# A change to a kernel

A Trainium2 kernel in raw Bass. Each change is traced through the code before it is run; then its result is given, and at the end why.

## The inputs

From the reference program:

~~~python
kernel_name = 'mk_decoder_preln_d1_seqx_r4_3ad1a2'
~~~

The reference program's inputs, by name, type and shape:

~~~text
x: float32 [4, 1024, 256]
ctx_1024: float32 [4, 77, 256]
mask_BxSxS2_ik1: int32 [4, 1024, 77]
L0_attn_Wq: float32 [256, 256]
L0_attn_bq: float32 [256]
L0_attn_Wk: float32 [256, 64]
L0_attn_bk: float32 [64]
L0_attn_Wv: float32 [256, 64]
L0_attn_bv: float32 [64]
L0_attn_Wo: float32 [256, 256]
L0_attn_bo: float32 [256]
L0_xattn_Wq: float32 [16, 256, 64]
L0_xattn_Wk: float32 [16, 256, 64]
L0_xattn_Wv: float32 [16, 256, 64]
L0_xattn_Wo: float32 [1024, 256]
L0_ffn_ln_scale: float32 [256]
L0_ffn_ln_bias: float32 [256]
L0_ffn_gate_w: float32 [8, 256]
L0_ffn_Wg: float32 [8, 256, 512]
L0_ffn_Wu: float32 [8, 256, 512]
L0_ffn_Wd: float32 [8, 512, 256]
L0_ffn_sWg: float32 [256, 512]
L0_ffn_sWu: float32 [256, 512]
L0_ffn_sWd: float32 [512, 256]
~~~

## The kernel

This version passes the check below. Parts that the changes do not touch are left out, as marked.

~~~python
import math
import concourse.bass as bass
from concourse import mybir
from contextlib import ExitStack
F32 = mybir.dt.float32
F32R = mybir.dt.float32r
BF16 = mybir.dt.bfloat16
I32 = mybir.dt.int32
U32 = mybir.dt.uint32
ALU = mybir.AluOpType
ACT = mybir.ActivationFunctionType
AX = mybir.AxisListType
P = 128
D = 256
# ... lines 15 to 18 left out
NT = B * TB
PRODUCTS = [(0, 0), (0, 1), (1, 0)]
# ... lines 21 to 28 left out
NE = 8
TOP = 2
NTM = (TOP * B * S + NE * (P - 1)) // P
# ... lines 32 to 37 left out
HALF = 512
# ... lines 39 to 45 left out
def at(i, per, plus):
    return i * per + plus
def peeled(i, below):
    return isinstance(i, int) and i < below
def staggered(eng, n, lags, step):
    depth = max(lags) + 1
    low = depth + 1 + (depth + 1) % 2
    for s in range(low):
        step(lambda lag, s=s: (s - lag, (s - lag) % 2) if 0 <= s - lag < n else None)
    if low < n:
        with eng.Fori(low // 2, n // 2) as j:
            for e in range(2):
                step(lambda lag, j=j, e=e: (j * 2 + (e - lag), (e - lag) % 2))
    for s in range(n, n + depth - 1):
        step(lambda lag, s=s: (s - lag, (s - lag) % 2) if 0 <= s - lag < n else None)
# ... lines 61 to 73 left out
    X, ident, VA, q_parts, k_parts = T["X"], T["ident"], T["VA"], T["q_parts"], T["k_parts"]
    with ExitStack() as ctx:
        def sb(name, shape, dt=F32):
            return ctx.enter_context(nc.sbuf_tensor(name, shape, dt))
        def sem(name):
            return ctx.enter_context(nc.semaphore(name))
# ... lines 80 to 92 left out
        psT = ctx.enter_context(nc.psum_tensor("psT", [P, 2, HALF], F32))
# ... lines 94 to 112 left out
        stored = [sem("stored_even"), sem("stored_odd")]
# ... lines 114 to 116 left out
        block = ctx.enter_context(nc.Block())
# ... lines 118 to 155 left out
            def step(quad):
                if t := quad(0):
                    i, e = t
                    pool.wait_ge(veps_done, at(i, 1, 1))
                    pool.tensor_tensor(rstd[:, e, :], var_eps[:, e, :], neg_half[:, :], ALU.pow).then_inc(rstd_done, 1)
                    pool.wait_ge(rstd_done, at(i, 1, 1))
                    if isinstance(i, int) and i in (1, 2):
                        top = (i - 1) * ROWS
                        pool.memset(T["KS"].bitcast(F32)[top + 2 * HD:top + ROWS, :, :], 1.0).then_inc(consts, 1)
                        pool.wait_ge(consts, 5 + i)
# ... lines 166 to 291 left out
        def sb(name, shape, dt=F32):
            return ctx.enter_context(nc.sbuf_tensor(name, shape, dt))
        def sem(name):
            return ctx.enter_context(nc.semaphore(name))
# ... lines 296 to 317 left out
        exp_done = sem("exp_done")
# ... lines 319 to 321 left out
        block = ctx.enter_context(nc.Block())
# ... lines 323 to 335 left out
            def load(i, slot):
                if not (isinstance(i, int) and i < SLOTS):
                    sp.wait_ge(pv_done, count(i, NC, -NC * (SLOTS - 1)))
                load_group(sp, T, i, slot)
# ... lines 340 to 488 left out
EARLY_TILES = 24
# ... lines 490 to 500 left out
    X, OU, ident = T["X"], T["OU"], T["ident"]
    with ExitStack() as ctx:
        def sb(name, shape, dt=F32):
            return ctx.enter_context(nc.sbuf_tensor(name, shape, dt))
        def sem(name):
            return ctx.enter_context(nc.semaphore(name))
# ... lines 507 to 513 left out
        psU = ctx.enter_context(nc.psum_tensor("psU", [P, 2, HALF], F32))
        psY = ctx.enter_context(nc.psum_tensor("psY", [P, 2, HALF], F32))
        w_in = sem("so_w_in")
# ... lines 517 to 523 left out
        y_done = sem("so_y_done")
        x_added = sem("so_x_added")
        block = ctx.enter_context(nc.Block())
        @block.sync
        def _(sp):
            sp.dma_start(wo[:, :, :], T["Wo"].rearrange("(k p) n -> p k n", p=P)).then_inc(w_in, 16)
            sp.dma_start(bo[:, :], T["bo"].rearrange("(a n) -> a n", a=1).to_broadcast([P, D])).then_inc(w_in, 16)
            def load(i, e):
                if not peeled(i, 2):
                    sp.wait_ge(rows_done, at(i, 1, -1))
                sp.dma_start(OT[:, e, :, :], OU[:, :, bass.ds(i * P, P)]).then_inc(sums_in[e], 16)
            load(0, 0)
            load(1, 1)
            with sp.Fori(1, NT // 2) as j:
                load(j * 2, 0)
                load(j * 2 + 1, 1)
            for e in range(2):
                sp.wait_ge(sums_in[e], 16 * (NT // 2))
        @block.gpsimd
        def _(pool):
            pool.wait_ge(w_in, 32)
            with pool.Fori(0, NT) as i:
                pool.tensor_tensor(X[:, i, :], X[:, i, :], bo[:, :], ALU.add).then_inc(bias_added, 1)
                pool.wait_ge(bias_added, at(i, 1, 1))
# ... lines 548 to 598 left out
        def _(act):
            def copy(i, e):
                act.wait_ge(turned, at(i, 1, 1))
                if not peeled(i, 2):
                    act.wait_ge(y_done, at(i, 1, -1))
                act.activation(ONT[:, e, :, :], psU[:, e, 0:D].rearrange("p (k n) -> p k n", k=KD), ACT.Copy).then_inc(turned_in, 1)
            copy(0, 0)
            copy(1, 1)
            with act.Fori(1, NT // 2) as j:
                copy(j * 2, 0)
                copy(j * 2 + 1, 1)
def phase_context(nc, T):
    ident, MX, VO, mx_kept, mx_in = T["ident"], T["MX"], T["VO"], T["mx_kept"], T["mx_in"]
    ORDER = [2, 3, 0, 1]
    with ExitStack() as ctx:
        def sb(name, shape, dt=F32):
            return ctx.enter_context(nc.sbuf_tensor(name, shape, dt))
        def sem(name):
            return ctx.enter_context(nc.semaphore(name))
# ... lines 618 to 625 left out
        psT = ctx.enter_context(nc.psum_tensor("psTc", [P, 1, HALF], F32))
# ... lines 627 to 639 left out
        block = ctx.enter_context(nc.Block())
# ... lines 641 to 673 left out
        def _(pool):
            pool.memset(VZ[:, :, :], 0.0).then_inc(cleared, 1)
# ... lines 676 to 786 left out
def phase_cross(nc, T):
    X, XF, LG, ident, MX, VO = T["X"], T["XF"], T["LG"], T["ident"], T["MX"], T["VO"]
    mx_kept, mx_in = T["mx_kept"], T["mx_in"]
    with ExitStack() as ctx:
        def sb(name, shape, dt=F32):
            return ctx.enter_context(nc.sbuf_tensor(name, shape, dt))
        def sem(name):
            return ctx.enter_context(nc.semaphore(name))
# ... lines 795 to 820 left out
        psY = ctx.enter_context(nc.psum_tensor("psYx", [P, 1, HALF], F32))
        L_LN, L_XT, L_S, L_SM, L_E, L_Y, L_XF, L_XR, L_RT, L_LM, L_LG = LAGS = range(11)
# ... lines 823 to 827 left out
        w_in = sem("n_w_in")
        shared_in, shared_high, shared_low, kept = sem("x_shared_in"), sem("x_shared_high"), sem("x_shared_low"), sem("x_kept")
# ... lines 830 to 846 left out
        exp_done = sem("x_exp_done")
# ... lines 848 to 851 left out
        y_done, y_in = sem("x_y_done"), sem("x_y_in")
        block = ctx.enter_context(nc.Block())
# ... lines 854 to 858 left out
        def _(sp):
# ... lines 860 to 864 left out
            def load(i):
                if i >= 2:
                    sp.wait_ge(s_in, 3 * (i - 2) + 3)
                sp.dma_start(mask[:, i % 2, :], mk[i, :, :]).then_inc(mask_in[i % 2], 16)
# ... lines 869 to 872 left out
            def keep(i):
                sp.wait_ge(xf_done, i + 1)
                sp.dma_start(T["xf_rows"][i * P:(i + 1) * P, :], XF[:, i, :]).then_inc(kept, 16)
                if i >= EARLY_TILES:
                    sp.dma_start(T["acc"][i * P:(i + 1) * P, :], X[:, i, :]).then_inc(kept, 16)
# ... lines 878 to 890 left out
        def _(pool):
            pool.memset(neg_half[:, :], -0.5).then_inc(const, 1)
# ... lines 893 to 902 stand in the diff
                    if not peeled(i, 2):
                        pool.wait_ge(exp_done, at(i, XH, -XH))
# ... lines 905 to 907 left out
                if t := tile(L_LN):
                    i, e = t
# ... lines 910 to 915 stand in the diff
                        pool.wait_ge(n_veps_done[n], at(i, 1, 1))
                        pool.tensor_tensor(n_rstd[:, n, e:e + 1], n_var_eps[:, n, e:e + 1], neg_half[:, :], ALU.pow).then_inc(n_rstd_done[n], 1)
                        pool.wait_ge(n_rstd_done[n], at(i, 1, 1))
            staggered(pool, NT, LAGS, step)
        @block.tensor
        def _(pe):
            def step(tile):
                def scores(banks):
                    if t := tile(L_S):
# ... lines 925 to 927 left out
                        for n in banks:
                            first, heads = SBANKS[n]
# ... lines 930 to 991 left out
        def _(dve):
# ... lines 993 to 1008 left out
            def add_eps(n, t):
                i, e = t
                _, _, source, source_done, out, done = norm(n, e)
                dve.wait_ge(source_done, at(i, 1, 1))
                dve.tensor_scalar(out, source[:, 1:2], LN_EPS, None, ALU.add).then_inc(done, 1)
            def step(tile):
# ... lines 1015 to 1085 left out
                if t := tile(L_LN):
# ... lines 1087 to 1090 left out
                    dve.tensor_scalar(xn[:, e, :], X[:, i, :], mean_var[:, e, 0:1], rstd[:, e:e + 1],
                                      ALU.subtract, ALU.mult).then_inc(xn_done, 1)
                if t := tile(L_XF):
                    aggregate(1, t)
                    add_eps(1, t)
# ... lines 1096 to 1104 stand in the diff
                        i, e = t
                        act.wait_ge(neg_done, at(i, 1, 1))
                        if heads[0] == 0 and not peeled(i, 2):
# ... lines 1108 to 1132 left out
                if t := tile(L_XT):
                    i, e = t
                    act.wait_ge(xt_done, at(i, 1, 1))
# ... lines 1136 to 1141 stand in the diff
KF = FI // P
TOPK_EPS = 1e-5
LATE = NT - EARLY_TILES
def tile_semaphores(stack, nc):
    return [stack.enter_context(nc.semaphore(f"tile_{name}")) for name in (
        "t_done", "t_high", "t_in", "g_done", "u_done", "silu_done", "h_done", "ht_done", "ht_high", "ht_in", "y_done", "y_in")]
def shared_places(nc, T):
    offset = (nc.sbuf_usable_end - 24 * 1024) // 32 * 32
    T["shared_from"] = offset
    T["shared_split"], T["shared_raw"] = [], []
    for name, shape in (("swg", [P, KD, FI]), ("swu", [P, KD, FI]), ("swd", [P, KF, D])):
        size = 4 * shape[1] * shape[2]
        high = nc.alloc_sbuf_tensor_at(f"{name}_high", shape, F32R, offset=offset)
        low = nc.alloc_sbuf_tensor_at(f"{name}_low", shape, F32R, offset=offset + size)
        T["shared_raw"].append(nc.alloc_sbuf_tensor_at(f"{name}_raw", shape, F32, offset=offset + size))
        T["shared_split"].append((high, low))
        offset += 2 * size
def expert_places(nc, T):
    T["split"] = []
    for weight, tokens in (("WG", "X"), ("WU", "XF")):
# ... lines 1162 to 1272 stand in the diff
            return ctx.enter_context(nc.semaphore(name))
        place = [T["place"]["WD"]]
        def sb(name, shape, dt=F32):
            t = nc.alloc_sbuf_tensor_at(name, shape, dt, offset=place[0])
            place[0] += -(-4 * math.prod(shape[1:]) // 32) * 32
            return t
        A3 = [P, NT, NE]
        top = sb("r_top", [P, NT])
        ex = sb("r_ex", A3)
# ... lines 1282 to 1290 left out
        before = sb("r_before", [P, P])
# ... lines 1292 to 1302 left out
        expert = sb("r_expert", [P, NTM])
# ... lines 1304 to 1310 left out
        max_off = sem("r_max_off")
        exp_done = sem("r_exp_done")
        chosen_done = sem("r_chosen_done")
        counted = sem("r_counted")
        slots_done = sem("r_slots_done")
        spare_set = sem("r_spare_set")
        scattered = sem("r_scattered")
        slots_in = sem("r_slots_in")
# ... lines 1319 to 1325 stand in the diff
            return ap.rearrange("p (a e) -> p a e", a=1).to_broadcast(A3)
        def route(dve):
# ... lines 1328 to 1394 left out
            link(dve.tensor_scalar(expert[:, :], tile_no[:, :], ends[:, c, 0:1], None, ALU.is_ge))
            for x in range(1, NE - 1):
# ... lines 1397 to 1453 stand in the diff
            pool.wait_ge(const, 1)
# ... lines 1455 to 1470 left out
            rows = slot_rows.rearrange("(p t) c -> p t c", p=P)
# ... lines 1472 to 1484 left out
        def _(pe):
            tensor(pe)
# ... lines 1487 to 1499 stand in the diff
        def sem(name):
            return ctx.enter_context(nc.semaphore(name))
# ... lines 1502 to 1508 stand in the diff
        psU = ctx.enter_context(nc.psum_tensor("m_psU", [P, 2, HALF], F32))
# ... lines 1510 to 1521 stand in the diff
                if i >= 2:
                    pool.wait_ge(t_done, base + i - 1)
                pool.indirect_dma_start(out=xt[:, i % 2, :], out_offset=None, in_=xf_rows,
                                        in_offset=bass.IndirectOffsetOnAxis(ap=tokens[:, i:i + 1], axis=0)).then_inc(x_in[i % 2], 16)
            def add(i):
                pool.wait_ge(y_in, base + i + 1)
                if i:
                    pool.wait_ge(added, 16 * i)
                pool.indirect_dma_start(out=acc, out_offset=bass.IndirectOffsetOnAxis(ap=tokens[:, i:i + 1], axis=0),
                                        in_=yt[:, i % 2, :], in_offset=None, compute_op=ALU.add).then_inc(added, 16)
            gather(0)
            for i in range(NTM + 2):
                if i + 1 < NTM:
                    gather(i + 1)
# ... lines 1536 to 1549 stand in the diff
                    if not peeled(i, 1):
                        pe.wait_ge(ht_in, at(i, 1, base))
                    for k in range(KF):
                        mm = pe.transpose(psH[:, 0, k * P:(k + 1) * P], SG[:, e, k * P:(k + 1) * P], ident[:, :])
                    mm.then_inc(ht_done, 1)
# ... lines 1555 to 1571 stand in the diff
                        mm = pe.transpose(psT[:, 0, k * P:(k + 1) * P], xt[:, e, k * P:(k + 1) * P], ident[:, :])
                    mm.then_inc(t_done, 1)
                if t := tile(2):
                    i, e = t
                    pe.wait_ge(ht_in, at(i, 1, base + 1))
# ... lines 1577 to 1588 stand in the diff
                    dve.tensor_tensor(xT[1][:, e, :, :], psT[:, 0, 0:D].rearrange("p (k n) -> p k n", n=P), xT[0][:, e, :, :],
                                      ALU.subtract).then_inc(t_in, 1)
                if t := tile(1):
                    i, e = t
                    dve.wait_ge(silu_done, at(i, 1, base + 1))
                    dve.wait_ge(u_done, at(i, 1, base + 1))
                    dve.tensor_tensor(SG[:, e, :], psU[:, e, :], SG[:, e, :], ALU.mult).then_inc(h_done, 1)
# ... lines 1596 to 1605 stand in the diff
                if t := tile(2):
                    i, e = t
# ... lines 1608 to 1614 stand in the diff
                    if not peeled(i, 2):
                        act.wait_ge(ht_done, at(i, 1, base - 1))
                    act.activation(SG[:, e, :], psG[:, e, :], ACT.Silu).then_inc(silu_done, 1)
                if t := tile(0):
                    i, e = t
                    act.wait_ge(t_done, at(i, 1, base + 1))
# ... lines 1621 to 1674 stand in the diff
            return nc.dram_tensor(name, shape, dt, kind="Internal").ap()
        T["place"] = {}
        def sb(stack, name, shape, dt=F32):
            T["place"][name] = -(-nc.sbuf_base // 32) * 32
            T[name] = stack.enter_context(nc.sbuf_tensor(name, shape, dt))
# ... lines 1680 to 1686 left out
        T["mx_in"] = ctx.enter_context(nc.semaphore("mx_in"))
        T["waited_dve"] = ctx.enter_context(nc.semaphore("waited_dve"))
        T["waited_pool"] = ctx.enter_context(nc.semaphore("waited_pool"))
        sb(ctx, "X", [P, NT, D])
        sb(ctx, "ident", [P, P])
# ... lines 1692 to 1701 left out
        sb(ctx, "XF", [P, NT, D])
        sb(ctx, "LG", [P, NT, NE])
        with ExitStack() as cross:
            T["MX"] = [cross.enter_context(nc.sbuf_tensor(f"MX_{part}", [P, 2, KD, XH * SC], F32R)) for part in ("high", "low")]
            sb(cross, "VO", [P, B, NPK, D])
            phase_context(nc, T)
# ... lines 1708 to 1713 stand in the diff
            sb(experts, "tile_expert", [P, NTM], I32)
            sb(experts, "WG", [P, NE, KD, FI])
            sb(experts, "WU", [P, NE, KD, FI])
            sb(experts, "WD", [P, NE, KF, D])
# ... lines 1718 to 1724 stand in the diff
    from concourse.bass_utils import run_bass_kernel_spmd
    def rows(name):
# ... lines 1727 to 1750 left out
    T = {name: nc.dram_tensor(f"in_{name}", a.shape, mybir.dt.from_np(a.dtype), kind="ExternalInput").ap()
         for name, a in arrays.items()}
# ... lines 1753 to 1756 left out
~~~

## The check

Each version is built for the chip and then run in the instruction-level simulator with its race detector on. The run must end, and the outputs must be finite and agree with the reference within bounds. A version can fail by a data race, a semaphore race, a deadlock, NaN or inf, wrong values, a read of memory that it has not written, or a refusal by the build. The simulator fills memory that was never written with NaN and refuses most reads of bytes that still belong to an earlier tile.

## Change 1, to the kernel above

~~~diff
--- before.py
+++ after.py
@@ -893,10 +893,6 @@
             pool.wait_ge(const, 1)
             pool.memset(PX[:, :, XH * SC:NPK * P], 0.0).then_inc(const, 1)
             pool.wait_ge(const, 2)
-            for n, (high, low) in enumerate(T["shared_split"]):
-                pool.wait_ge(shared_high, n + 1)
-                pool.tensor_tensor(low[:, :, :], T["shared_raw"][n][:, :, :], high[:, :, :], ALU.subtract).then_inc(shared_low, 1)
-                pool.wait_ge(shared_low, n + 1)
             def step(tile):
                 if t := tile(L_S):
                     i, e = t
@@ -910,6 +906,12 @@
                     pool.wait_ge(veps_done, at(i, 1, 1))
                     pool.tensor_tensor(rstd[:, e:e + 1], var_eps[:, e:e + 1], neg_half[:, :], ALU.pow).then_inc(rstd_done, 1)
                     pool.wait_ge(rstd_done, at(i, 1, 1))
+                if (t := tile(L_E)) and isinstance(t[0], int) and t[0] < len(T["shared_split"]):
+                    n = t[0]
+                    high, low = T["shared_split"][n]
+                    pool.wait_ge(shared_high, n + 1)
+                    pool.tensor_tensor(low[:, :, :], T["shared_raw"][n][:, :, :], high[:, :, :], ALU.subtract).then_inc(shared_low, 1)
+                    pool.wait_ge(shared_low, n + 1)
                 for n, lag in enumerate((L_Y, L_XF)):
                     if t := tile(lag):
                         i, e = t
@@ -1096,9 +1098,6 @@
             staggered(dve, NT, LAGS, step)
         @block.scalar
         def _(act):
-            act.wait_ge(shared_in, 16 * 3)
-            for n, (high, low) in enumerate(T["shared_split"]):
-                act.activation(high[:, :, :], T["shared_raw"][n][:, :, :], ACT.Copy).then_inc(shared_high, 1)
             def step(tile):
                 def exps(heads):
                     if t := tile(L_SM):
@@ -1136,6 +1135,10 @@
                     if not peeled(i, 2):
                         act.wait_ge(s_done, at(i, 3, -3))
                     act.activation(xnT[0][:, e, :, :], psX[:, 0, 0:D].rearrange("p (k n) -> p k n", n=P), ACT.Copy).then_inc(xt_high, 1)
+                if (t := tile(L_S)) and isinstance(t[0], int) and t[0] < len(T["shared_split"]):
+                    n = t[0]
+                    act.wait_ge(shared_in, 16 * 3)
+                    act.activation(T["shared_split"][n][0][:, :, :], T["shared_raw"][n][:, :, :], ACT.Copy).then_inc(shared_high, 1)
                 exps(range(EARLY, XH))
             staggered(act, NT, LAGS, step)
 FI = 512
@@ -1162,111 +1165,119 @@
         high, low = (nc.alloc_sbuf_tensor_at(f"m_{place}_split", [P, NE, KD, FI], F32R, offset=T["place"][place])
                      for place in (tokens, weight))
         T["split"].append((T[weight], high, low))
-def shared_tiles(nc, ctx, T, tag, n, base, high_base, x_of, x_ready, beside, result):
+STRAIGHT = 14
+LOOPED = 6
+SPLIT_AT = {8: 6, 10: 7}
+LOAD_ORDER = [6, 7, 0, 1, 2, 3, 4, 5]
+def stepped(eng, n, straight, step, beside):
+    for s in range(straight):
+        step(lambda lag, s=s: (s - lag, (s - lag) % 2) if s >= lag else None)
+        beside(eng, s)
+    with eng.Fori(straight // 2, n // 2) as j:
+        for e in range(2):
+            step(lambda lag, j=j, e=e: (j * 2 + (e - lag), (e - lag) % 2))
+        beside(eng, j)
+    for s in (n, n + 1):
+        step(lambda lag, s=s: (s - lag, (s - lag) % 2) if s - lag < n else None)
+def shared_tiles(nc, ctx, T, xt, x_in, beside, result):
     ident = T["ident"]
     wg, wu, wd = T["shared_split"]
     def sb(name, shape, dt=F32):
-        return ctx.enter_context(nc.sbuf_tensor(f"{tag}_{name}", shape, dt))
+        return ctx.enter_context(nc.sbuf_tensor(f"e_{name}", shape, dt))
     def psum(name, banks):
-        return ctx.enter_context(nc.psum_tensor(f"{tag}_{name}", [P, banks, HALF], F32))
+        return ctx.enter_context(nc.psum_tensor(f"e_{name}", [P, banks, HALF], F32))
     xfT = [sb(f"xfT{part}", [P, 2, KD, P], F32R) for part in range(2)]
     SG = sb("silu", [P, 2, FI])
     HT = [sb(f"hT{part}", [P, 2, KF, P], F32R) for part in range(2)]
     psG, psU, psT, psH, psY = psum("psG", 2), psum("psU", 2), psum("psT", 1), psum("psH", 1), psum("psY", 1)
     t_done, t_high, t_in, g_done, u_done, silu_done, h_done, ht_done, ht_high, ht_in, y_done, y_in = T["tile_sems"]
-    steps = n + 2
     def tensor(pe):
-        for s in range(steps):
-            beside["tensor"](pe, s)
-            i = s - 2
-            if 0 <= i < n:
-                pe.wait_ge(h_done, base + i + 1)
-                if i:
-                    pe.wait_ge(ht_in, base + i)
+        def step(tile):
+            if t := tile(2):
+                i, e = t
+                pe.wait_ge(h_done, at(i, 1, 1))
+                if not peeled(i, 1):
+                    pe.wait_ge(ht_in, at(i, 1, 0))
                 for k in range(KF):
-                    mm = pe.transpose(psH[:, 0, k * P:(k + 1) * P], SG[:, i % 2, k * P:(k + 1) * P], ident[:, :])
+                    mm = pe.transpose(psH[:, 0, k * P:(k + 1) * P], SG[:, e, k * P:(k + 1) * P], ident[:, :])
                 mm.then_inc(ht_done, 1)
-            i = s - 1
-            if 0 <= i < n:
-                pe.wait_ge(t_in, base + i + 1)
+            if t := tile(1):
+                i, e = t
+                pe.wait_ge(t_in, at(i, 1, 1))
                 for w, bank, done, read in ((wg, psG, g_done, silu_done), (wu, psU, u_done, h_done)):
-                    if i >= 2:
-                        pe.wait_ge(read, base + i - 1)
+                    if not peeled(i, 2):
+                        pe.wait_ge(read, at(i, 1, -1))
                     for k in range(KD):
                         for a, b in PRODUCTS:
-                            mm = pe.matmul(bank[:, i % 2, :], xfT[a][:, i % 2, k, :], w[b][:, k, :], start=(k == 0 and (a, b) == PRODUCTS[0]),
+                            mm = pe.matmul(bank[:, e, :], xfT[a][:, e, k, :], w[b][:, k, :], start=(k == 0 and (a, b) == PRODUCTS[0]),
                                            stop=(k == KD - 1 and (a, b) == PRODUCTS[-1]))
                     mm.then_inc(done, 1)
-            i = s
-            if i < n:
-                x_ready(pe, i)
-                if i:
-                    pe.wait_ge(t_in, base + i)
+            if t := tile(0):
+                i, e = t
+                pe.wait_ge(x_in[e], at(i - e, 8, 16))
+                if not peeled(i, 1):
+                    pe.wait_ge(t_in, at(i, 1, 0))
                 for k in range(KD):
-                    mm = pe.transpose(psT[:, 0, k * P:(k + 1) * P], x_of(i)[:, k * P:(k + 1) * P], ident[:, :])
+                    mm = pe.transpose(psT[:, 0, k * P:(k + 1) * P], xt[:, e, k * P:(k + 1) * P], ident[:, :])
                 mm.then_inc(t_done, 1)
-            i = s - 2
-            if 0 <= i < n:
-                pe.wait_ge(ht_in, base + i + 1)
-                if i:
-                    pe.wait_ge(y_in, base + i)
+            if t := tile(2):
+                i, e = t
+                pe.wait_ge(ht_in, at(i, 1, 1))
+                if not peeled(i, 1):
+                    pe.wait_ge(y_in, at(i, 1, 0))
                 for k in range(KF):
                     for a, b in PRODUCTS:
-                        mm = pe.matmul(psY[:, 0, 0:D], HT[a][:, i % 2, k, :], wd[b][:, k, :], start=(k == 0 and (a, b) == PRODUCTS[0]),
+                        mm = pe.matmul(psY[:, 0, 0:D], HT[a][:, e, k, :], wd[b][:, k, :], start=(k == 0 and (a, b) == PRODUCTS[0]),
                                        stop=(k == KF - 1 and (a, b) == PRODUCTS[-1]))
                 mm.then_inc(y_done, 1)
+        stepped(pe, EARLY_TILES, STRAIGHT, step, beside["tensor"])
     def vector(dve):
-        for s in range(steps):
-            i = s - 2
-            if 0 <= i < n:
-                dve.wait_ge(ht_high, high_base + i + 1)
-                dve.tensor_tensor(HT[1][:, i % 2, :, :], psH[:, 0, :].rearrange("p (k n) -> p k n", n=P), HT[0][:, i % 2, :, :],
+        def step(tile):
+            if t := tile(2):
+                i, e = t
+                dve.wait_ge(ht_high, at(i, 1, 1))
+                dve.tensor_tensor(HT[1][:, e, :, :], psH[:, 0, :].rearrange("p (k n) -> p k n", n=P), HT[0][:, e, :, :],
                                   ALU.subtract).then_inc(ht_in, 1)
-            i = s
-            if i < n:
-                dve.wait_ge(t_high, base + i + 1)
-                dve.tensor_tensor(xfT[1][:, i % 2, :, :], psT[:, 0, 0:D].rearrange("p (k n) -> p k n", n=P), xfT[0][:, i % 2, :, :],
+            if t := tile(0):
+                i, e = t
+                dve.wait_ge(t_high, at(i, 1, 1))
+                dve.tensor_tensor(xfT[1][:, e, :, :], psT[:, 0, 0:D].rearrange("p (k n) -> p k n", n=P), xfT[0][:, e, :, :],
                                   ALU.subtract).then_inc(t_in, 1)
-            i = s - 1
-            if 0 <= i < n:
-                dve.wait_ge(silu_done, base + i + 1)
-                dve.wait_ge(u_done, base + i + 1)
-                dve.tensor_tensor(SG[:, i % 2, :], psU[:, i % 2, :], SG[:, i % 2, :], ALU.mult).then_inc(h_done, 1)
-            i = s - 2
-            if 0 <= i < n:
-                dve.wait_ge(y_done, base + i + 1)
+            if t := tile(1):
+                i, e = t
+                dve.wait_ge(silu_done, at(i, 1, 1))
+                dve.wait_ge(u_done, at(i, 1, 1))
+                dve.tensor_tensor(SG[:, e, :], psU[:, e, :], SG[:, e, :], ALU.mult).then_inc(h_done, 1)
+            if t := tile(2):
+                i, e = t
+                dve.wait_ge(y_done, at(i, 1, 1))
                 result(dve, i, psY[:, 0, 0:D]).then_inc(y_in, 1)
-            beside["vector"](dve, s)
-        beside["vector"](dve, steps)
+        stepped(dve, EARLY_TILES, STRAIGHT, step, beside["vector"])
     def scalar(act):
-        for s in range(steps):
-            i = s - 2
-            if 0 <= i < n:
-                act.wait_ge(ht_done, base + i + 1)
-                if i >= 2:
-                    act.wait_ge(y_done, base + i - 1)
-                act.activation(HT[0][:, i % 2, :, :], psH[:, 0, :].rearrange("p (k n) -> p k n", n=P), ACT.Copy).then_inc(ht_high, 1)
-            i = s - 1
-            if 0 <= i < n:
-                act.wait_ge(g_done, base + i + 1)
-                if i >= 2:
-                    act.wait_ge(ht_done, base + i - 1)
-                act.activation(SG[:, i % 2, :], psG[:, i % 2, :], ACT.Silu).then_inc(silu_done, 1)
-            i = s
-            if i < n:
-                act.wait_ge(t_done, base + i + 1)
-                if i >= 2:
-                    act.wait_ge(u_done, base + i - 1)
-                act.activation(xfT[0][:, i % 2, :, :], psT[:, 0, 0:D].rearrange("p (k n) -> p k n", n=P), ACT.Copy).then_inc(t_high, 1)
-            beside["scalar"](act, s)
-        beside["scalar"](act, steps)
+        def step(tile):
+            if t := tile(2):
+                i, e = t
+                act.wait_ge(ht_done, at(i, 1, 1))
+                if not peeled(i, 2):
+                    act.wait_ge(y_done, at(i, 1, -1))
+                act.activation(HT[0][:, e, :, :], psH[:, 0, :].rearrange("p (k n) -> p k n", n=P), ACT.Copy).then_inc(ht_high, 1)
+            if t := tile(1):
+                i, e = t
+                act.wait_ge(g_done, at(i, 1, 1))
+                if not peeled(i, 2):
+                    act.wait_ge(ht_done, at(i, 1, -1))
+                act.activation(SG[:, e, :], psG[:, e, :], ACT.Silu).then_inc(silu_done, 1)
+            if t := tile(0):
+                i, e = t
+                act.wait_ge(t_done, at(i, 1, 1))
+                if not peeled(i, 2):
+                    act.wait_ge(u_done, at(i, 1, -1))
+                act.activation(xfT[0][:, e, :, :], psT[:, 0, 0:D].rearrange("p (k n) -> p k n", n=P), ACT.Copy).then_inc(t_high, 1)
+        stepped(act, EARLY_TILES, STRAIGHT, step, beside["scalar"])
     return tensor, vector, scalar
-SPLIT_ORDER = [7, 6, 0, 1, 2, 3, 4, 5]
-def split_step(x):
-    return min(max(10 + 2 * SPLIT_ORDER.index(x), 4 * x + 7 if 4 * x < EARLY_TILES else 0), EARLY_TILES + 2)
 def phase_early(nc, T):
     X, XF, LG, tile_expert, slots, tokens = T["X"], T["XF"], T["LG"], T["tile_expert"], T["slots"], T["tokens"]
-    acc, slot_rows = T["acc"], T["slot_rows"]
+    slot_rows, acc_t = T["slot_rows"], T["acc"].rearrange("(t p) d -> t p d", p=P)
     t_done, y_in = T["tile_sems"][0], T["tile_sems"][-1]
     with ExitStack() as ctx:
         def sem(name):
@@ -1319,7 +1330,7 @@
         w_in = [sem(f"m_w_in_{q}") for q in range(NE // 2)]
         wd_in = sem("m_wd_in")
         w_high, w_low = sem("m_w_high"), sem("m_w_low")
-        kept = [sem(f"e_kept_{q}") for q in range(EARLY_TILES // 4)]
+        kept = sem("e_kept")
         def over_e(ap):
             return ap.rearrange("p (t a) -> p t a", a=1).to_broadcast(A3)
         def over_t(ap):
@@ -1397,57 +1408,89 @@
                 link(dve.scalar_tensor_tensor(expert[:, :], tile_no[:, :], ends[:, c, x:x + 1], expert[:, :], ALU.is_ge, ALU.add))
             dve.tensor_copy(tile_expert[:, :], expert[:, :]).then_inc(slots_done, 1)
         chain = route(nc.vector)
+        def split_high(act, x, n):
+            for w, high, low in T["split"]:
+                act.activation(high[:, bass.ds(x, 1), :, :], w[:, bass.ds(x, 1), :, :], ACT.Copy).then_inc(w_high, 1)
+        def split_low(dve, x, n):
+            for m, (w, high, low) in enumerate(T["split"]):
+                dve.wait_ge(w_high, at(n, 2, m + 1))
+                dve.tensor_tensor(low[:, bass.ds(x, 1), :, :], w[:, bass.ds(x, 1), :, :], high[:, bass.ds(x, 1), :, :],
+                                  ALU.subtract).then_inc(w_low, 1)
+        def place_free(act, x):
+            act.wait_ge(kept, at(x, 64, 64))
+            act.wait_ge(t_done, at(x, 4, 4))
         def vector_beside(dve, s):
-            next(chain, None)
-            for x in SPLIT_ORDER:
-                if split_step(x) == s:
-                    for n, (w, high, low) in enumerate(T["split"]):
-                        dve.wait_ge(w_high, 2 * SPLIT_ORDER.index(x) + n + 1)
-                        dve.tensor_tensor(low[:, x, :, :], w[:, x, :, :], high[:, x, :, :], ALU.subtract).then_inc(w_low, 1)
+            if isinstance(s, int):
+                next(chain, None)
+                if s in SPLIT_AT:
+                    split_low(dve, SPLIT_AT[s], SPLIT_AT[s] - LOOPED)
+            else:
+                split_low(dve, s - STRAIGHT // 2, s - STRAIGHT // 2 + NE - LOOPED)
         def scalar_beside(act, s):
-            if s == 0:
-                act.wait_ge(max_off, 1)
-                act.activation(ex[:, :, :], ex[:, :, :], ACT.Exp).then_inc(exp_done, 1)
-            for x in SPLIT_ORDER:
-                if split_step(x) == s:
-                    act.wait_ge(w_in[SPLIT_ORDER.index(x) // 2], 64)
-                    if 4 * x < EARLY_TILES:
-                        act.wait_ge(kept[x], 16 * 4)
-                        act.wait_ge(t_done, 4 * x + 4)
-                    for w, high, low in T["split"]:
-                        act.activation(high[:, x, :, :], w[:, x, :, :], ACT.Copy).then_inc(w_high, 1)
+            if isinstance(s, int):
+                if s == 0:
+                    act.wait_ge(max_off, 1)
+                    act.activation(ex[:, :, :], ex[:, :, :], ACT.Exp).then_inc(exp_done, 1)
+                if s in SPLIT_AT:
+                    if s == min(SPLIT_AT):
+                        for pair_in in w_in:
+                            act.wait_ge(pair_in, 64)
+                    split_high(act, SPLIT_AT[s], SPLIT_AT[s] - LOOPED)
+            else:
+                place_free(act, s - STRAIGHT // 2)
+                split_high(act, s - STRAIGHT // 2, s - STRAIGHT // 2 + NE - LOOPED)
         def tensor_beside(pe, s):
-            if s == 6:
+            if isinstance(s, int) and s == 4:
                 pe.wait_ge(const, 2)
                 pe.wait_ge(chosen_done, 1)
                 flat = both[:, :, :].rearrange("p t e -> p (t e)")
                 pe.matmul(ps[:, 0, :, :].rearrange("p t e -> p (t e)"), before[:, :], flat, start=True, stop=True)
                 pe.matmul(ps[:, 1, :, :].rearrange("p t e -> p (t e)"), ones[:, :], flat, start=True, stop=True).then_inc(counted, 1)
         def add_to_x(dve, i, y):
-            return dve.tensor_tensor(X[:, i, :], y, X[:, i, :], ALU.add)
+            return dve.tensor_tensor(X[:, bass.ds(i, 1), :], y.rearrange("p (a n) -> p a n", a=1), X[:, bass.ds(i, 1), :], ALU.add)
+        xt = ctx.enter_context(nc.sbuf_tensor("e_x", [P, 2, D], F32))
+        x_in = T["x_in"]
         tensor, vector, scalar = shared_tiles(
-            nc, ctx, T, "e", EARLY_TILES, 0, 0, lambda i: XF[:, i, :], lambda pe, i: None,
-            {"tensor": tensor_beside, "vector": vector_beside, "scalar": scalar_beside}, add_to_x)
+            nc, ctx, T, xt, x_in, {"tensor": tensor_beside, "vector": vector_beside, "scalar": scalar_beside}, add_to_x)
         assert nc.sbuf_base <= T["shared_from"]
         block = ctx.enter_context(nc.Block())
         @block.sync
         def _(sp):
-            for x in SPLIT_ORDER:
+            def load(i, e):
+                sp.dma_start(xt[:, e, :], XF[:, bass.ds(i, 1), :]).then_inc(x_in[e], 16)
+            def keep(i):
+                sp.wait_ge(y_in, at(i, 1, 1))
+                sp.dma_start(acc_t[bass.ds(i, 1), :, :], X[:, bass.ds(i, 1), :]).then_inc(kept, 16)
+            load(0, 0)
+            load(1, 1)
+            for n, x in enumerate(LOAD_ORDER):
                 for name in ("Wg", "Wu"):
-                    sp.dma_start(T[name.upper()][:, x, :, :], T[name][x, :, :].rearrange("(k p) n -> p k n", p=P)).then_inc(w_in[SPLIT_ORDER.index(x) // 2], 16)
-            for i in range(EARLY_TILES):
-                if i == EARLY_TILES - 2:
-                    sp.wait_ge(slots_in, 16)
-                    sp.wait_ge(slots_done, 2)
-                    for x in range(NE):
-                        sp.dma_start(T["WD"][:, x, :, :], T["Wd"][x, :, :].rearrange("(k p) n -> p k n", p=P)).then_inc(wd_in, 16)
-                sp.wait_ge(y_in, i + 1)
-                sp.dma_start(acc[i * P:(i + 1) * P, :], X[:, i, :]).then_inc(kept[i // 4], 16)
-            for pair_in in w_in:
-                sp.wait_ge(pair_in, 64)
+                    sp.dma_start(T[name.upper()][:, x, :, :], T[name][x, :, :].rearrange("(k p) n -> p k n", p=P)).then_inc(w_in[n // 2], 16)
+            def pair(j):
+                sp.wait_ge(t_done, at(j, 2, 2))
+                load(j * 2 + 2, 0)
+                if not peeled(j, 2):
+                    sp.wait_ge(kept, at(j, 32, -32))
+                load(j * 2 + 3, 1)
+                if not peeled(j, 1):
+                    keep(j * 2 - 2)
+                    keep(j * 2 - 1)
+            pair(0)
+            pair(1)
+            with sp.Fori(2, EARLY_TILES // 2 - 1) as j:
+                pair(j)
+            sp.wait_ge(slots_in, 16)
+            sp.wait_ge(slots_done, 2)
+            for x in range(NE):
+                sp.dma_start(T["WD"][:, x, :, :], T["Wd"][x, :, :].rearrange("(k p) n -> p k n", p=P)).then_inc(wd_in, 16)
+            for i in range(EARLY_TILES - 4, EARLY_TILES):
+                keep(i)
+                if i % 2:
+                    sp.wait_ge(kept, 16 * i + 16)
             sp.wait_ge(wd_in, 16 * NE)
-            for stored in kept:
-                sp.wait_ge(stored, 16 * 4)
+            sp.wait_ge(kept, 16 * EARLY_TILES)
+            for e in range(2):
+                sp.wait_ge(x_in[e], 8 * EARLY_TILES)
         @block.gpsimd
         def _(pool):
             pool.memset(ones[:, :], 1.0).then_inc(const, 1)
@@ -1487,13 +1530,18 @@
         @block.vector
         def _(dve):
             vector(dve)
+            split_low(dve, LOOPED - 1, NE - 1)
             dve.wait_ge(slots_done, 2)
         @block.scalar
         def _(act):
             scalar(act)
+            place_free(act, LOOPED - 1)
+            split_high(act, LOOPED - 1, NE - 1)
 def phase_experts(nc, T):
     ident, WD, tile_expert, slots, tokens = (T[k] for k in ("ident", "WD", "tile_expert", "slots", "tokens"))
     xf_rows, acc = T["xf_rows"], T["acc"]
+    out = T["out"].rearrange("b s d -> (b s) d")
+    first = EARLY_TILES * P
     with ExitStack() as ctx:
         def sb(name, shape, dt=F32):
             return ctx.enter_context(nc.sbuf_tensor(name, shape, dt))
@@ -1502,7 +1550,9 @@
         xt = sb("m_x", [P, 2, D])
         xT = [sb(f"m_xT{part}", [P, 2, KD, P], F32R) for part in range(2)]
         SG = sb("m_silu", [P, 2, FI])
+        ht_place = -(-nc.sbuf_base // 32) * 32
         HT = sb("m_hT", [P, 2, KF, P])
+        HL = [nc.alloc_sbuf_tensor_at("m_hT_high", [P, 2, KF, P], F32R, offset=ht_place), sb("m_hT_low", [P, 2, KF, P], F32R)]
         yt = sb("m_y", [P, 2, D])
         assert nc.sbuf_base <= T["shared_from"]
         psG = ctx.enter_context(nc.psum_tensor("m_psG", [P, 2, HALF], F32))
@@ -1510,12 +1560,54 @@
         psT = ctx.enter_context(nc.psum_tensor("m_psT", [P, 1, HALF], F32))
         psH = ctx.enter_context(nc.psum_tensor("m_psH", [P, 1, HALF], F32))
         psY = ctx.enter_context(nc.psum_tensor("m_psY", [P, 2, HALF], F32))
-        x_in = [sem("m_x_even"), sem("m_x_odd")]
-        t_done, t_high, t_in, g_done, u_done, silu_done, h_done, ht_done, _, ht_in, y_done, y_in = T["tile_sems"]
+        x_in = T["x_in"]
+        t_done, t_high, t_in, g_done, u_done, silu_done, h_done, ht_done, ht_high, ht_in, y_done, y_in = T["tile_sems"]
         base = EARLY_TILES
+        N = NTM + LATE
         added = sem("m_added")
+        acc_in = [sem("m_acc_even"), sem("m_acc_odd")]
+        stored = [sem("m_stored_even"), sem("m_stored_odd")]
+        copied = sem("m_copied")
         block = ctx.enter_context(nc.Block())
-        SPLIT = T["split"]
+        SPLIT, SHARED = T["split"], T["shared_split"]
+        def late(i):
+            return isinstance(i, int) and i >= NTM
+        def steps(eng, step):
+            for s in range(4):
+                step(lambda lag, s=s: (s - lag, (s - lag) % 2) if s >= lag else None)
+            with eng.Fori(2, NTM // 2) as j:
+                for e in range(2):
+                    step(lambda lag, j=j, e=e: (j * 2 + (e - lag), (e - lag) % 2))
+            for s in range(NTM, N + 2):
+                step(lambda lag, s=s: (s - lag, (s - lag) % 2) if s - lag < N else None)
+        @block.sync
+        def _(sp):
+            def load(i):
+                sp.wait_ge(t_done, base + i - 1)
+                sp.dma_start(xt[:, i % 2, :], xf_rows[first + (i - NTM) * P:first + (i - NTM + 1) * P, :]).then_inc(x_in[i % 2], 16)
+            def load_sum(i):
+                if i >= NTM + 2:
+                    sp.wait_ge(stored[i % 2], 16 * ((i - NTM) // 2))
+                sp.dma_start(yt[:, i % 2, :], acc[first + (i - NTM) * P:first + (i - NTM + 1) * P, :]).then_inc(acc_in[i % 2], 16)
+            def store(i):
+                sp.wait_ge(y_in, base + i + 1)
+                sp.dma_start(out[first + (i - NTM) * P:first + (i - NTM + 1) * P, :], yt[:, i % 2, :]).then_inc(stored[i % 2], 16)
+            for i in range(NTM, NTM + 3):
+                load(i)
+            sp.wait_ge(added, 16 * NTM)
+            load_sum(NTM)
+            load_sum(NTM + 1)
+            sp.dma_start(out[0:first, :].rearrange("(p r) d -> p (r d)", p=P),
+                         acc[0:first, :].rearrange("(p r) d -> p (r d)", p=P)).then_inc(copied, 16)
+            for i in range(NTM, N):
+                if i + 3 < N:
+                    load(i + 3)
+                store(i)
+                if i + 2 < N:
+                    load_sum(i + 2)
+            sp.wait_ge(copied, 16)
+            for e in range(2):
+                sp.wait_ge(stored[e], 16 * (LATE // 2))
         @block.gpsimd
         def _(pool):
             def gather(i):
@@ -1536,14 +1628,12 @@
                 if i >= 2:
                     add(i - 2)
             pool.wait_ge(added, 16 * NTM)
-            for e in range(2):
-                pool.wait_ge(x_in[e], 16 * (NTM // 2))
         @block.tensor
         def _(pe):
             def expert_of(i):
                 return pe.value_load(tile_expert[0:1, bass.ds(i, 1)], min_val=0, max_val=NE - 1)
             def step(tile):
-                expert = {lag: expert_of(tile(lag)[0]) for lag in (1, 2) if tile(lag)}
+                expert = {lag: expert_of(tile(lag)[0]) for lag in (1, 2) if tile(lag) and not late(tile(lag)[0])}
                 if t := tile(2):
                     i, e = t
                     pe.wait_ge(h_done, at(i, 1, base + 1))
@@ -1555,17 +1645,18 @@
                 if t := tile(1):
                     i, e = t
                     pe.wait_ge(t_in, at(i, 1, base + 1))
-                    for (_, *w), bank, done, read in ((SPLIT[0], psG, g_done, silu_done), (SPLIT[1], psU, u_done, h_done)):
+                    for n, (bank, done, read) in enumerate(((psG, g_done, silu_done), (psU, u_done, h_done))):
                         if not peeled(i, 2):
                             pe.wait_ge(read, at(i, 1, base - 1))
                         for k in range(KD):
                             for a, b in PRODUCTS:
-                                mm = pe.matmul(bank[:, e, :], xT[a][:, e, k, :], w[b][:, expert[1], k, :], start=(k == 0 and (a, b) == PRODUCTS[0]),
+                                w = SHARED[n][b][:, k, :] if late(i) else SPLIT[n][1 + b][:, expert[1], k, :]
+                                mm = pe.matmul(bank[:, e, :], xT[a][:, e, k, :], w, start=(k == 0 and (a, b) == PRODUCTS[0]),
                                                stop=(k == KD - 1 and (a, b) == PRODUCTS[-1]))
                         mm.then_inc(done, 1)
                 if t := tile(0):
                     i, e = t
-                    pe.wait_ge(x_in[e], at(i - e, 8, 16))
+                    pe.wait_ge(x_in[e], at(i - e, 8, 8 * base + 16))
                     if not peeled(i, 1):
                         pe.wait_ge(t_in, at(i, 1, base))
                     for k in range(KD):
@@ -1577,12 +1668,22 @@
                     if not peeled(i, 2):
                         pe.wait_ge(y_in, at(i, 1, base - 1))
                     for k in range(KF):
-                        mm = pe.matmul(psY[:, e, 0:D], HT[:, e, k, :], WD[:, expert[2], k, :], start=(k == 0), stop=(k == KF - 1))
+                        if late(i):
+                            for a, b in PRODUCTS:
+                                mm = pe.matmul(psY[:, e, 0:D], HL[a][:, e, k, :], SHARED[2][b][:, k, :], start=(k == 0 and (a, b) == PRODUCTS[0]),
+                                               stop=(k == KF - 1 and (a, b) == PRODUCTS[-1]))
+                        else:
+                            mm = pe.matmul(psY[:, e, 0:D], HT[:, e, k, :], WD[:, expert[2], k, :], start=(k == 0), stop=(k == KF - 1))
                     mm.then_inc(y_done, 1)
-            staggered(pe, NTM, range(3), step)
+            steps(pe, step)
         @block.vector
         def _(dve):
             def step(tile):
+                if (t := tile(2)) and late(t[0]):
+                    i, e = t
+                    dve.wait_ge(ht_high, base + i - NTM + 1)
+                    dve.tensor_tensor(HL[1][:, e, :, :], psH[:, 0, :].rearrange("p (k n) -> p k n", n=P), HL[0][:, e, :, :],
+                                      ALU.subtract).then_inc(ht_in, 1)
                 if t := tile(0):
                     i, e = t
                     dve.wait_ge(t_high, at(i, 1, base + 1))
@@ -1596,10 +1697,14 @@
                 if t := tile(2):
                     i, e = t
                     dve.wait_ge(y_done, at(i, 1, base + 1))
-                    if not peeled(i, 2):
-                        dve.wait_ge(added, at(i, 16, -16))
-                    dve.tensor_scalar(yt[:, e, :], psY[:, e, 0:D], slots[:, bass.ds(i, 1), 0], None, ALU.mult).then_inc(y_in, 1)
-            staggered(dve, NTM, range(3), step)
+                    if late(i):
+                        dve.wait_ge(acc_in[e], 16 * ((i - NTM) // 2 + 1))
+                        dve.tensor_tensor(yt[:, e, :], psY[:, e, 0:D], yt[:, e, :], ALU.add).then_inc(y_in, 1)
+                    else:
+                        if not peeled(i, 2):
+                            dve.wait_ge(added, at(i, 16, -16))
+                        dve.tensor_scalar(yt[:, e, :], psY[:, e, 0:D], slots[:, bass.ds(i, 1), 0], None, ALU.mult).then_inc(y_in, 1)
+            steps(dve, step)
         @block.scalar
         def _(act):
             def step(tile):
@@ -1608,7 +1713,10 @@
                     act.wait_ge(ht_done, at(i, 1, base + 1))
                     if not peeled(i, 2):
                         act.wait_ge(y_done, at(i, 1, base - 1))
-                    act.activation(HT[:, e, :, :], psH[:, 0, :].rearrange("p (k n) -> p k n", n=P), ACT.Copy).then_inc(ht_in, 1)
+                    if late(i):
+                        act.activation(HL[0][:, e, :, :], psH[:, 0, :].rearrange("p (k n) -> p k n", n=P), ACT.Copy).then_inc(ht_high, 1)
+                    else:
+                        act.activation(HT[:, e, :, :], psH[:, 0, :].rearrange("p (k n) -> p k n", n=P), ACT.Copy).then_inc(ht_in, 1)
                 if t := tile(1):
                     i, e = t
                     act.wait_ge(g_done, at(i, 1, base + 1))
@@ -1621,54 +1729,7 @@
                     if not peeled(i, 2):
                         act.wait_ge(u_done, at(i, 1, base - 1))
                     act.activation(xT[0][:, e, :, :], psT[:, 0, 0:D].rearrange("p (k n) -> p k n", n=P), ACT.Copy).then_inc(t_high, 1)
-            staggered(act, NTM, range(3), step)
-def phase_late(nc, T):
-    out = T["out"].rearrange("b s d -> (b s) d")
-    acc, xf_rows, y_in = T["acc"], T["xf_rows"], T["tile_sems"][-1]
-    first = EARLY_TILES * P
-    with ExitStack() as ctx:
-        def sem(name):
-            return ctx.enter_context(nc.semaphore(name))
-        xl = ctx.enter_context(nc.sbuf_tensor("l_x", [P, LATE, D], F32))
-        al = ctx.enter_context(nc.sbuf_tensor("l_acc", [P, LATE, D], F32))
-        x_in = [sem("l_x_first"), sem("l_x_rest")]
-        acc_in = sem("l_acc_in")
-        stored = sem("l_stored")
-        def x_ready(pe, i):
-            if i in (0, 2):
-                pe.wait_ge(x_in[i // 2], 16)
-        def add_to_acc(dve, i, y):
-            if i == 0:
-                dve.wait_ge(acc_in, 16)
-            return dve.tensor_tensor(al[:, i, :], y, al[:, i, :], ALU.add)
-        def nothing(engine, s):
-            return None
-        base = EARLY_TILES + NTM
-        tensor, vector, scalar = shared_tiles(
-            nc, ctx, T, "l", LATE, base, EARLY_TILES, lambda i: xl[:, i, :], x_ready, {"tensor": nothing, "vector": nothing, "scalar": nothing}, add_to_acc)
-        assert nc.sbuf_base <= T["shared_from"]
-        block = ctx.enter_context(nc.Block())
-        @block.sync
-        def _(sp):
-            rows = xf_rows[first:NT * P, :].rearrange("(t p) d -> p t d", p=P)
-            sp.dma_start(xl[:, 0:2, :], rows[:, 0:2, :]).then_inc(x_in[0], 16)
-            sp.dma_start(xl[:, 2:LATE, :], rows[:, 2:LATE, :]).then_inc(x_in[1], 16)
-            sp.dma_start(al[:, :, :], acc[first:NT * P, :].rearrange("(t p) d -> p t d", p=P)).then_inc(acc_in, 16)
-            sp.dma_start(out[0:first, :].rearrange("(p r) d -> p (r d)", p=P),
-                         acc[0:first, :].rearrange("(p r) d -> p (r d)", p=P)).then_inc(stored, 16)
-            for i in range(LATE):
-                sp.wait_ge(y_in, base + i + 1)
-                sp.dma_start(out[first + i * P:first + (i + 1) * P, :], al[:, i, :]).then_inc(stored, 16)
-            sp.wait_ge(stored, 16 * (1 + LATE))
-        @block.tensor
-        def _(pe):
-            tensor(pe)
-        @block.vector
-        def _(dve):
-            vector(dve)
-        @block.scalar
-        def _(act):
-            scalar(act)
+            steps(act, step)
 def decoder_layer(nc, T):
     with ExitStack() as ctx:
         def dram(name, shape, dt):
@@ -1708,6 +1769,7 @@
             shared_places(nc, T)
             phase_cross(nc, T)
         T["tile_sems"] = tile_semaphores(ctx, nc)
+        T["x_in"] = [ctx.enter_context(nc.semaphore(f"tile_x_{e}")) for e in ("even", "odd")]
         with ExitStack() as experts:
             sb(experts, "slots", [P, NTM, 2])
             sb(experts, "tokens", [P, NTM], U32)
@@ -1718,7 +1780,6 @@
             expert_places(nc, T)
             phase_early(nc, T)
             phase_experts(nc, T)
-        phase_late(nc, T)
 def kernel(**inputs):
     import numpy as np
     import concourse.bacc as bacc
~~~

### Trace

1. Hunks in order.
- Cross, pool: the `shared_low` subtractions move from the prologue to the first three tiles of `L_E`.
- Cross, act: the `shared_high` copies move to the first three tiles of `L_S`.
- `shared_tiles` becomes looped through `stepped`, with input from `xt` (2 slots) under `x_in`. It drops bases.
- Early phase: one semaphore `kept` replaces six. `place_free`, `split_high` and `split_low` are looped. The sync queue gets `load`, `keep` and `pair`. The route chain runs only at int `s`.
- Experts: `HL` overlays `HT`, and the late tiles join the same pipeline with new `acc_in`, `stored`, `copied`. `phase_late` is removed, and `x_in` is shared by both phases.

2. Cross. With eleven lags, `depth` is 11 and `low` is 12, so steps 0 to 11 are static. Act copies n=0,1,2 at s=2,3,4, after `shared_in` 48. Pool subtracts at s=4,5,6 after `shared_high` n+1. Can pool block act? Pool step n+4 needs act step n+2, which is earlier in the pipeline. `low` overlays `raw`, and `pool.wait_ge(shared_high, n + 1)` puts act's read first. That closes.

3. Sizes. An expert of WG is KD*FI*4 = 4096 bytes, which is four tiles of X (D*4 = 1024). `4 * x < EARLY_TILES` and the overlay of eight experts fit NT=32 and LATE=8. High of expert x therefore overwrites X and XF tiles 4x to 4x+3.

4. Early input. `load(0,0)` and `load(1,1)` come first; pair(0) waits t_done 2, then loads 2 and 3; pair(10) waits t_done 22 and loads 22 and 23. PE waits `at(i - e, 8, 16)`: 16 for tiles 0 and 1, 32 for 2 and 3, 192 for 22 and 23. Each reload of a slot follows the transpose that waited for the slot's previous load, so increments on one `x_in[e]` never mix. The closing waits of 192 match 12 loads each.

5. Splits. Experts 6 and 7 go at s=8 and 10 with n=0,1; the loop j=7..11 does x=0..4 with n=2..6; the tail does x=5, n=7. DVE waits `w_high` 2n+m+1, ending at 16, which matches. Experts 6 and 7 overwrite tiles 24 to 31, which the early loads never read. Act at j=7 waits kept 64, and sp's keeps 0..3 come from pairs 1 and 2, so there is no cycle.

6. `kept`. Could a wait be met by other increments than the intended ones? pair(1) keeps 0,1. pair(2) first executes `sp.wait_ge(kept, at(j, 32, -32))` = 32, then keeps 2,3. pair(9) waits 256, then keeps 16,17. pair(10) waits 288, then keeps 18,19. Through here at most one pair is in flight and each target is a pair boundary. `place_free(3)` needs 256, and pair(9) puts that wait before keep(16), so it is sound.

7. Tail of the same queue. `sp.Fori(2, EARLY_TILES // 2 - 1)` ends with j=10. No pair(11) exists, so no `kept` wait of 320 is issued on sp. Next come `slots_in` 16, `slots_done` 2, eight WD DMA starts on `wd_in`, then keep(20) after y_in 21 and keep(21) after y_in 22. Only then comes `wait_ge(kept, 352)`. Keeps 18,19,20,21 can all be in flight on one semaphore.

8. Who waits in between? Act at j=11 executes `place_free(4)`: `act.wait_ge(kept, 320)`, meant for tiles 0..19. Is keep(20) ordered behind that wait? y_in 21 needs DVE step 22, ht_high 21 from act step 22, and PE step 22. y_in 22 needs act step 23. `beside(eng, j)` with j=11 comes after steps 22 and 23 on act, so both y_in values can be reached while act still stands at 320. The WD starts wait for nothing on `kept`. keep(22) needs act step 24 and is thus behind the wait, but 20 and 21 are not. The Trainium skill (DMA: Bandwidth & Descriptors) says that two DMAs in flight on one semaphore may fill each other's count, since engines finish independently and an issuing queue is not FIFO in completion. Value 320 can hence be met with increments of keep(20) while keep(18) or keep(19) still reads X. Act would then write `high[:, 4]` over X tiles 16 to 19. The old per-four `kept[x]` had kept these counts apart.

9. Route chain. It now gets 14 `next` calls instead of 27, and PE waits `chosen_done` after step 4 instead of before step 6. The number of yields is in left out lines, so neither can be judged.

10. Experts. Gather tiles wait `8 * base + 16` = 208 at first, which continues from 192. Late load NTM waits t_done base+NTM-1, so its slot has been read. `load_sum(NTM)` follows added 16*NTM, and all those y tiles arise by step NTM+1, needing only loads NTM and NTM+1. No cycle. store(i) precedes load_sum(i+2), which waits `stored[i % 2]` 16*((i+2-NTM)//2). ht_high starts at 24 and the late waits begin at 25. HL high overlays HT; act waits y_done of tile i-2 before writing its slot. PSUM `psH` is released by `ht_in`, raised by DVE for late tiles after act's read. These hold, given NTM even, whose adjustment is not printed.

11. Operand forms: `keep` moves [P,1,D] to [1,P,D] with equal element count; the Trainium skill does not say whether the builder wants equal shapes. Space: experts add 4096 bytes through `m_hT_low`, early adds 2048 for `e_x`. The visible tensors total about 166.5 KB plus 20480 bytes against a start near 188416, if 208 KiB is usable. It seems to fit narrowly, but omitted allocations prevent a total.

12. Weighing: the traced fault is the `kept` wait at 320, which increments of keeps 20 and 21 may satisfy. The overlap of X tiles 18 and 19 is its consequence. Build shape and chain length stay unseen and rank below. The forecast is a semaphore race on `e_kept`, with some chance that completion is modelled in queue order and the version passes.

Verdict before the run: it fails with a semaphore race (chance of passing: 36 in 100).

### Result

The version failed with a semaphore race.

~~~text
SemaphoreRace: Activation (I-18587) waits for semaphore $243 e_kept >= 320, which can be met by SP (I-15040) (incremented it to 304), SP (I-15052) (incremented it to 320) and also by SP (I-15052) (incremented it to 320), SP (I-15066) (incremented it to 336): on hardware the wait may pass after either.
~~~

## Trying a fix

Steps 7 and 8 found it: Activation's `e_kept >= 320` is `place_free(4)`, SP's I-15040 and I-15052 are keeps 18 and 19, and I-15066, reaching 336, is keep(20). SP must observe 320 before keep(20), as its loop does before each later pair.

~~~diff
--- before.py
+++ after.py
@@ -1484,4 +1484,5 @@
             for x in range(NE):
                 sp.dma_start(T["WD"][:, x, :, :], T["Wd"][x, :, :].rearrange("(k p) n -> p k n", p=P)).then_inc(wd_in, 16)
+            sp.wait_ge(kept, 16 * (EARLY_TILES - 4))
             for i in range(EARLY_TILES - 4, EARLY_TILES):
                 keep(i)
~~~

With 20 tiles counted at 320, keep(20) is ordered after the increments that Activation's wait counts, so it cannot stand in for them. The 352 wait already separates keeps 22 and 23. The new wait needs only stores already issued, so it adds no deadlock. The remaining risk is a fault in the reworked experts phase that this one hid; its printed counts close, which makes passing more likely than not. Chance of passing: 77 in 100.

The patched version stopped with an error in the simulator.

~~~text
RuntimeError: Attempt to update semaphore #224 tile_x_even in software dma but it must start at 0 and instead its value is 192
~~~

### A second try, on top of the first

The race on `e_kept` is gone; a fault that it hid now shows. The message names `tile_x_even` at 192 when a software DMA first updates it. SP's early `load` makes 12 loads of 16 per parity, 192, on `T["x_in"]`; `phase_experts` takes the same pair, so gather(0) on Pool meets 192. The Trainium skill (DMA: Bandwidth & Descriptors) asks for a dedicated semaphore that is 0 at its first DMA use. The line `x_in = T["x_in"]` in `phase_experts` set it off; the base `8 * base + 16` follows from it. Gathers need their own pair starting at 0. The late SP loads there are the same mixture, so they get a third pair, waited at `16 * ((i - NTM) // 2 + 1)`. Both issuers wait for their totals at the end, as the earlier gathers did.

~~~diff
--- before.py
+++ after.py
@@ -1562,5 +1562,6 @@
         psH = ctx.enter_context(nc.psum_tensor("m_psH", [P, 1, HALF], F32))
         psY = ctx.enter_context(nc.psum_tensor("m_psY", [P, 2, HALF], F32))
-        x_in = T["x_in"]
+        x_in = [sem("m_x_even"), sem("m_x_odd")]
+        late_in = [sem("m_late_even"), sem("m_late_odd")]
         t_done, t_high, t_in, g_done, u_done, silu_done, h_done, ht_done, ht_high, ht_in, y_done, y_in = T["tile_sems"]
         base = EARLY_TILES
@@ -1586,5 +1587,5 @@
             def load(i):
                 sp.wait_ge(t_done, base + i - 1)
-                sp.dma_start(xt[:, i % 2, :], xf_rows[first + (i - NTM) * P:first + (i - NTM + 1) * P, :]).then_inc(x_in[i % 2], 16)
+                sp.dma_start(xt[:, i % 2, :], xf_rows[first + (i - NTM) * P:first + (i - NTM + 1) * P, :]).then_inc(late_in[i % 2], 16)
             def load_sum(i):
                 if i >= NTM + 2:
@@ -1610,4 +1611,5 @@
             for e in range(2):
                 sp.wait_ge(stored[e], 16 * (LATE // 2))
+                sp.wait_ge(late_in[e], 16 * (LATE // 2))
         @block.gpsimd
         def _(pool):
@@ -1630,4 +1632,6 @@
                     add(i - 2)
             pool.wait_ge(added, 16 * NTM)
+            for e in range(2):
+                pool.wait_ge(x_in[e], 16 * (NTM // 2))
         @block.tensor
         def _(pe):
@@ -1658,5 +1662,8 @@
                 if t := tile(0):
                     i, e = t
-                    pe.wait_ge(x_in[e], at(i - e, 8, 8 * base + 16))
+                    if late(i):
+                        pe.wait_ge(late_in[e], 16 * ((i - NTM) // 2 + 1))
+                    else:
+                        pe.wait_ge(x_in[e], at(i - e, 8, 16))
                     if not peeled(i, 1):
                         pe.wait_ge(t_in, at(i, 1, base))
~~~

Gather semaphores now start at 0 and count only Pool's gathers; PE again waits 16 for the first of each parity. Late loads count 16 to 64 per parity, each reload following the transpose that waited for its predecessor. Four more semaphores are taken while the early phase's are released. The gathers' closing totals assume `NTM` even, as the removed waits did. A later fault at the late tiles, never yet reached, remains possible but looks less likely than a pass. Chance of passing: 80 in 100.

The patched version passed the check.

The passing run confirms both cures, though the patched version was not run on a chip. The change's sharing of one `x_in` pair by both phases is given up, and keep(20) can no longer be issued before keeps 18 and 19 have landed. No run tested the closing waits on `x_in` and `late_in`, or the third pair, alone. The late loads could also have stayed on `T["x_in"]`, counted from 192, since only SP would then raise it.

## Why change 1 failed

The skill page on DMA decides the first fault: up to 16 engines add to a completion semaphore independently, so two DMAs in flight on one semaphore can fill each other's count. Before the change, `kept[x]` counted four tiles each and was awaited at its full 64, so no store of a later tile could stand in. A chip could be harmed: `split_high` would overwrite X tiles 16 to 19 while a store still reads 18 or 19, so `acc` would get wrong rows (not run).

The second fault rests on the same page's rule that a DMA semaphore is dedicated and stands at 0 at its first DMA use. The simulator applies it to the first update by a software DMA, here the indirect gathers from Pool: SP's early loads did start the pair at 0, but the first gather finds 192. Before the change, `m_x_even` and `m_x_odd` belonged to `phase_experts` and only gathers raised them. A correct base in the waits does not help, because the refusal concerns the value at the first update. The runs do not show what a chip would do there.

The trace in hindsight. The forecast was right. Step 8 decided the first result, on step 7's finding that no `pair(11)` exists. The second fault lay in step 10, which took 208 as a sound continuation from 192; the arithmetic holds, but the step did not ask which kind of DMA raises the semaphore and from what value. Step 9 rested on left-out yields, step 10 also on an even NTM, and step 11 on omitted allocations and an untested shape rule. The patched version's pass settles that the chain finishes, the tensors fit and the `keep` access patterns build, since the patches touch neither the chain, the allocated tensors nor `keep`.

To carry over. When several DMA completion semaphores are merged into one, check for each awaited value, on every queue, that no DMA whose increments lie beyond that value can be issued before the value is fully reached. Check the peeled tail after the loop too, where the per-trip wait is missing. When phases share a semaphore, check also which kind of DMA raises it: a software DMA needs it at 0 at its first update, whatever base the waits carry.
